# A change to a kernel

A Trainium2 kernel in raw Bass. Each change is traced through the code before it is run; then its result is given, and at the end why.

## The inputs

The reference program's inputs, by name, type and shape:

~~~text
x: float32 [128, 128, 256]
adj: int32 [128, 128, 128]
L0_gnn_W: float32 [256, 256]
L0_gnn_a_src: float32 [4, 64]
L0_gnn_a_dst: float32 [4, 64]
L1_gnn_weight: float32 [3, 256, 256]
L1_gnn_w_ih: float32 [768, 256]
L1_gnn_w_hh: float32 [768, 256]
L1_gnn_b_ih: float32 [768]
L1_gnn_b_hh: float32 [768]
L2_gnn_adj: float32 [1]
L2_gnn_weight: float32 [4, 256, 256]
L2_gnn_bias: float32 [256]
L3_gnn_W: float32 [256, 256]
L3_gnn_a: float32 [1, 512]
~~~

## The kernel

This version passes the check below. Parts that the changes do not touch are left out, as marked.

~~~python
from contextlib import ExitStack
import concourse.bass as bass
from concourse import mybir
F32 = mybir.dt.float32
F32R = mybir.dt.float32r
I32 = mybir.dt.int32
ALU = mybir.AluOpType
ACT = mybir.ActivationFunctionType
AX_X, AX_XY = mybir.AxisListType.X, mybir.AxisListType.XY
P = 128
MASKED = 1.0e30
EPS = 1.0e-5
ALPHA = 0.2
# ... lines 14 to 25 stand in the diff
    "gru_agg": ("light",), "gru_turn": ("light",), "gru_fin": ("light", "yf"),
    "prep_hh": ("prep",), "prep_ih": ("prep",), "prep_wl": ("prep",), "prep_w3": ("prep",), "prep_mul": ("prep",),
# ... lines 28 to 34 stand in the diff
    if name == "att_xt" and not blocked(*a):
        out.append("light")
    if name == "att_wh":
# ... lines 38 to 50 left out
    if name == "att_norm" and a[0] == "pre" and (a[1] % 2 == 1 or a[1] == 0):
        out.append("x1")
    return out
HALF = """
att_pv(post,-3,1)
# ... lines 56 to 68 stand in the diff
        rel_h1(-2,1)  att_exp(pre,1,0)  gru_turn(-1,1,1)
gru_r(0,0,1)  att_norm(post,-3,1)  rel_y1(-2,1)  att_spread(pre,1,1,0)  att_scores(post,-2,0,0)
# ... lines 71 to 85 stand in the diff
gru_in(-1,2,1)  att_pt(pre,1,1,0)  att_pt(pre,1,1,1)  post_load(-1,0)  gru_n(-1,2,1)  att_norm(pre,1,0)  att_rows(post,-2,1)
        att_spread(post,-2,1,0)
gru_agg(0,1,0)
gru_agg(0,1,1)  att_pv(pre,1,1)  att_exp(pre,1,1)  gru_new(-1,2,1)  att_res(pre,1,1)
gru_hn(0,1,0)
gru_rzh(0,1,0)  gru_fin(-1,0)  att_norm(pre,1,1)  rel_bias(-1,0)
# ... lines 92 to 223 left out
gru_in(-1,2,1)  gru_n(-1,2,1)  rel_y1(-2)  gru_new(-1,2,1)  att_prob(post,-3)  att_pt(post,-3,0)  rel_rest(-2)  gru_fin(-1,0)
        att_pv(post,-3)  gru_norm(-1,0)  post_load(-1)  rel_bias(-1)  rel_norm(-2)  rel_adjt(-1)  att_xt(post,-2)
        rel_mask(-1)  att_exp(post,-3)  att_res(post,-3)  att_wh(post,-2,0)  rel_h1(-1)  att_wh(post,-2,1)
        att_direct(post,-2,0)  att_store(post,-4)  rel_y1(-1)  rel_rest(-1)  att_prob(post,-2)  att_pt(post,-2,0)
        att_pv(post,-2)  att_norm(post,-3)  rel_norm(-1)  att_xt(post,-1)  att_exp(post,-2)  att_store(post,-3)
        att_res(post,-2)  att_wh(post,-1,0)  att_wh(post,-1,1)  att_direct(post,-1,0)  att_norm(post,-2)  att_prob(post,-1)
        att_pt(post,-1,0)  att_pv(post,-1)  att_exp(post,-1)  att_store(post,-2)  att_res(post,-1)  att_norm(post,-1)
        att_store(post,-1)
# ... lines 232 to 237 stand in the diff
    for word in text.split():
        name, args = word[:-1].split("(")
        steps.append((name,) + tuple(a if a in ("pre", "post") else int(a) for a in args.split(",") if a))
    return steps
def placed(step, t, halves):
    name, a = step[0], step[1:]
    kind, a = (a[:1], a[1:]) if name.startswith("att") else ((), a)
    k = t + a[0]
    if name.startswith("gru"):
# ... lines 247 to 253 stand in the diff
    def from_end(step):
        name, a = step[0], step[1:]
        at = 1 if name.startswith("att") else 0
        return (name,) + a[:at] + (a[at] + (halves if name.startswith("gru") else 2 * halves - 2),) + a[at + 1:]
    first, last = steps_of(FIRST), [from_end(s) for s in steps_of(LAST)]
# ... lines 259 to 273 left out
def bass_gnn_stack(nc, x, adj, L0_gnn_W, L0_gnn_a_src, L0_gnn_a_dst, L1_gnn_weight, L1_gnn_w_ih,
                   L1_gnn_w_hh, L1_gnn_b_ih, L1_gnn_b_hh, L2_gnn_adj, L2_gnn_weight, L2_gnn_bias,
                   L3_gnn_W, L3_gnn_a, out):
    B, N, D = x.shape
    R = L2_gnn_weight.shape[0]
    H0, F0 = L0_gnn_a_src.shape
    C = D // P
    G3 = 3 * D
    NL = L1_gnn_weight.shape[0]
    HALVES, UNITS = B // 4 + 1, B // 2
    assert N == P and C == 2 and B % 8 == 0 and HALVES >= 10 and R == 4 and NL == 3
    order = program_order(HALVES)
# ... lines 286 to 290 left out
    with ExitStack() as ctx:
        def sb(name, shape, dt=F32):
            return ctx.enter_context(nc.sbuf_tensor(name, shape, dt))
        def sem(name):
            return ctx.enter_context(nc.semaphore(name))
        psum = ctx.enter_context(nc.psum_tensor("psum", [P, 8, 512], F32))
        ident = sb("ident", [P, P])
# ... lines 298 to 313 left out
        with ExitStack() as early:
# ... lines 315 to 323 left out
            parts = [tmp(f"part{i}", [P, B // SCANS, N], I32) for i in range(SLOTS["scan"])]
        g_hn = [sb(f"g_hn{c}", [P, 512]) for c in range(2)]
        g_r, g_n = sb("g_r", [P, 512]), sb("g_n", [P, 512])
# ... lines 327 to 333 stand in the diff
        y_t[1] = sb("y_t1", [P, 2, D])
        x3 = [sb(f"x3{i}", [P, 2, D]) for i in range(SLOTS["x3"])]
        out_t, last_hn = sb("out_t", [P, 2, D]), sb("last_hn", [P, 2 * D])
        last_cells = [sb(f"last_{what}0", [P, 2, P]) for what in ("scores", "turned")]
        x1[0], ht[0], y_t[0] = sb("x10", [P, 4, D]), sb("ht0", [P, C, 4 * P]), sb("y_t0", [P, 2, D])
        adj_i = [sb(f"adj_i{i}", [P, 2, P], I32) for i in range(2)]
        xs = [sb(f"x_blocks{i}", [P, C, 2 * P]) for i in range(SLOTS["xs"])]
# ... lines 341 to 345 left out
        moments = [sb(f"moments{i}", [P, 2, 2]) for i in range(4)]
# ... lines 347 to 353 stand in the diff
        edges = [sb(f"edges{b}", [P, 4, P]) for b in range(2)]
        ht_h = [sb(f"ht_h{b}", [P, C, 4 * P], F32R) for b in range(2)]
        ht_l = [sb(f"ht_l{b}", [P, C, 4 * P], F32R) for b in range(2)]
        hn = sb("hn", [P, 4, D])
# ... lines 358 to 363 stand in the diff
                self.w_h, self.w_l = w_h, w_l
                cells = heads if heads > 1 else 2
                self.pen = [sb(f"{name}_pen{i}", [P, 2, P]) for i in range(SLOTS[kind + "_pen"])]
# ... lines 367 to 374 left out
                self.kept = [nc.dram_tensor(f"{name}_kept{i}", (2, heads, P), F32, kind="Internal").ap() for i in range(2)]
                self.xt_psum = sem("%s_xt_psum" % name)
                self.xt_high = sem("%s_xt_high" % name)
# ... lines 378 to 395 left out
                self.y_ready = sem("%s_y_ready" % name)
# ... lines 397 to 410 stand in the diff
        s_hr_ps, s_hr, s_yr_ps, s_yr = sem("hr_psum"), sem("hr_ready"), sem("rest_psum"), sem("rest_added")
        s_x3, s_outn, s_out = sem("x3_ready"), sem("out_ready"), sem("out_stored")
# ... lines 413 to 420 left out
        s_rested = sem("relations_added")
# ... lines 422 to 430 left out
        s_part = [sem(f"part_loaded{i}") for i in range(SLOTS["scan"])]
        s_scan, s_top, s_top_ps, s_others = sem("parts_scanned"), sem("tops_joined"), sem("top_turned"), sem("others_ready")
        block = ctx.enter_context(nc.Block())
        LIGHT, PREP = psum[:, 0:4, :], psum[:, 4:8, :]
        PIECES = [s for s in order if s[0] in ("prep_hh", "prep_ih", "prep_wl", "prep_w3", "prep_mul")]
        def prepped(eng, *step):
            eng.wait_ge(s_prep_lo, PIECES.index(step) + 1)
# ... lines 438 to 463 left out
        def ring(resource, *step):
            n = uses[(resource,) + step]
            return n % SLOTS[resource], n // SLOTS[resource]
# ... lines 467 to 472 stand in the diff
        def scores_slot(kind, u, q):
            return slot(kind + "_t", "att_spread" if u in ROWED[kind] else "att_direct", kind, u, q)
# ... lines 475 to 477 left out
        def after(eng, semaphore, value):
            if value > 0:
                eng.wait_ge(semaphore, value)
        def stand(eng):
            eng.sem_inc(s_stood, 1)
        def last_read(resource, name, *a):
            if name.startswith("att"):
                kind, u, q = a[0], a[1], a[2] if len(a) > 2 else 0
                L = LAY[kind]
                return {
                    ("light", "att_xt"): (L.xt_low, u + 1), ("light", "att_wh"): (L.wh_ready, 2 * u + q + 1),
                    ("rows", "att_rows"): (L.rows_kept, u in ROWED[kind] and 64 * (rowed(kind, u) + 1)),
                    ("light", "att_direct"): (L.shifted, scores_done(L, u, q)), (kind + "_t", "att_direct"): (L.pt_psum, L.qs * u + q + 1),
                    ("light", "att_pt"): (L.pt_ready, L.qs * u + q + 1), ("light", "att_pv"): (L.hn_ready, u + 1),
                    ("xt", "att_xt"): (L.wh_psum, 2 * u + 2), ("wh", "att_wh"): (L.pv_psum, u + 1),
                    (kind + "_t", "att_spread"): (L.pt_psum, L.qs * u + q + 1), (kind + "_pt", "att_pt"): (L.pv_psum, u + 1),
                    (kind + "_hn", "att_pv"): (L.y_ready, u + 1),
# ... lines 495 to 511 stand in the diff
                }[resource, name], a[0] + 1
            if name == "gru_load":
                return s_edges, a[0] + 1
            if name == "gru_turn0":
                return s_ht0_l, 2 * a[0] + a[1] + 1
            if name == "gru_agg":
# ... lines 518 to 528 left out
        def take(eng, resource, *step):
            n = uses[(resource,) + step]
            if n >= SLOTS[resource]:
                eng.wait_ge(*last_read(resource, *takers[resource][n - SLOTS[resource]]))
            return n % SLOTS[resource]
# ... lines 534 to 537 left out
        def t_slots(kind, u):
            return [(scores_slot(kind, u, q if kind == "pre" else 0), h if kind == "pre" else q, q, h)
                    for q in range(2) for h in range(LAY[kind].heads)]
        @block.sync
        def _(sp):
# ... lines 543 to 558 stand in the diff
            def load_first():
                sp.dma_start(w0_raw[:], L0_gnn_W.rearrange("(c p) o -> p c o", p=P)).then_inc(s_w0, 16)
            def load_hh():
                sp.dma_start(hh_raw[:], L1_gnn_w_hh.rearrange("(m p) d -> p m d", p=P)).then_inc(s_hh, 16)
            def load_ih():
                sp.dma_start(ih_raw[:], L1_gnn_w_ih.rearrange("(m p) d -> p m d", p=P)).then_inc(s_ih, 16)
            def load_wl():
                sp.dma_start(wl_raw[:], L1_gnn_weight.rearrange("l (c p) e -> p l c e", p=P)).then_inc(s_wl, 16)
            def load_rest():
                sp.dma_start(w3_raw[:], L3_gnn_W.rearrange("(o p) i -> p o i", p=P)).then_inc(s_rest, 16)
                sp.dma_start(wr1_raw[:], L2_gnn_weight[0].rearrange("(c p) o -> p c o", p=P)).then_inc(s_rest, 16)
                sp.dma_start(wrs[:], L2_gnn_weight[1:R].rearrange("r (c p) o -> p r c o", p=P)).then_inc(s_rest, 16)
            def scan(n):
                i = take(sp, "scan", "scan", n)
                size = B // SCANS
                sp.dma_start(parts[i][:], adj[n * size:(n + 1) * size].rearrange("g n m -> n g m")).then_inc(s_part[i], 16)
            def att_rows(kind, u):
                L, i = LAY[kind], slot("rows", "att_rows", kind, u)
                n = rowed(kind, u)
                sp.wait_ge(L.rows_ready, n + 1)
                for spread in L.spread:
                    after(sp, spread, 16 * (n - 1))
                for b in range(P // TURN):
                    rows = score_rows[i][(b + 1) * TURN - L.heads:(b + 1) * TURN]
                    sp.dma_start(L.kept[n % 2][:, :, b * TURN:(b + 1) * TURN].rearrange("q h n -> h q n"), rows).then_inc(L.rows_kept, 16)
            def att_spread(kind, u, q):
                L, i = LAY[kind], rowed(kind, u) % 2
                ti = take(sp, kind + "_t", "att_spread", kind, u, q)
                sp.wait_ge(L.rows_kept, 64 * (rowed(kind, u) + 1))
                n = L.heads if kind == "pre" else 2
# ... lines 589 to 595 stand in the diff
            mm, turn = nc.tensor.matmul, nc.tensor.transpose
            any_other = None
# ... lines 598 to 601 left out
            def flag():
                i = take(pe, "light", "flag")
                pe.wait_ge(s_top, 1)
                turn(LIGHT[0:1, i, 0:P], top[:], ident[:]).then_inc(s_top_ps, 1)
# ... lines 606 to 643 left out
            def att_xt(kind, u):
# ... lines 645 to 647 left out
                if kind == "pre":
                    if u == 0:
                        pe.wait_ge(s_id, 1)
                    xi, rounds = ring("x", "pre_load", u)
                    pe.wait_ge(s_x[xi], 16 * (rounds + 1))
                    src = x_in[xi]
                else:
                    pe.wait_ge(s_x3, u + 1)
# ... lines 656 to 659 left out
                last.then_inc(L.xt_psum, 1)
            def att_wh(kind, u, q):
# ... lines 662 to 669 left out
            def att_direct(kind, u, q):
# ... lines 671 to 678 left out
            def att_pt(kind, u, q):
                L, i = LAY[kind], take(pe, "light", "att_pt", kind, u, q)
                cells = [s for s in t_slots(kind, u) if kind == "post" or s[2] == q]
                pe.wait_ge(L.prob, 2 * L.heads * u + (L.heads * (q + 1) if kind == "pre" else 2))
                for k, (ti, at, _, _) in enumerate(cells):
                    last = turn(LIGHT[:, i, k * P:(k + 1) * P], L.scores[ti][:, at, :], ident[:])
                last.then_inc(L.pt_psum, 1)
            def att_pv(kind, u):
                L, i = LAY[kind], take(pe, "light", "att_pv", kind, u)
                w = slot("wh", "att_wh", kind, u, 0)
                pe.wait_ge(L.pt_ready, L.qs * (u + 1))
                for q in range(2):
                    for h in range(L.heads):
                        pi = slot(kind + "_pt", "att_pt", kind, u, q if kind == "pre" else 0)
                        at = (q * L.heads + h) * L.f
# ... lines 694 to 705 stand in the diff
                    for q in range(2):
                        last = mm(dst[:, (2 * c + q) * P:(2 * c + q + 1) * P], x2[b][:, at + q, c * P:(c + 1) * P], mask[:, q, :], start=True, stop=True)
                return last
            def rel_h1(u):
                i = take(pe, "light", "rel_h1", u)
                pe.wait_ge(s_x2, u + 1)
                pe.wait_ge(s_mt1, u + 1)
                neighbours(LIGHT[:, i, :], u, mt1).then_inc(s_h1_ps, 1)
            def rel_y1(u):
# ... lines 715 to 723 left out
            def rel_rest(u):
# ... lines 725 to 727 left out
                with pe.If(any_other > 0):
                    for r in range(2, R + 1):
                        n = (R - 1) * u + r - 1
                        pe.wait_ge(s_mtr, n)
                        if r > 2:
                            pe.wait_ge(s_yr, n + -1)
                        neighbours(LIGHT[:, i, :], u, mtr).then_inc(s_hr_ps, 1)
# ... lines 735 to 746 left out
            def gru_agg(k, l, c):
                i = take(pe, "light", "gru_agg", k, l, c)
                if l == 0:
                    pe.wait_ge(s_x1, units(k)[-1] + 1)
                    pe.wait_ge(s_edges, k + 1)
# ... lines 752 to 766 left out
            def gru_hn(k, l, c):
# ... lines 768 to 775 left out
            def gru_rzh(k, l, c):
                after(pe, s_r, half_of_turn(k, l, c) - 1)
                accumulate(R_PS[:, nodes_of(k)], gate_terms(rows_of(0, c), whh_h, whh_l, ht_h[k % 2], ht_l[k % 2], nodes_of(k)), True, False)
                after(pe, s_z, half_of_turn(k, l, c) - 1)
                accumulate(Z_PS[:, nodes_of(k)], gate_terms(rows_of(1, c), whh_h, whh_l, ht_h[k % 2], ht_l[k % 2], nodes_of(k)), True, False)
# ... lines 781 to 784 left out
            def gru_z(k, l, c):
                accumulate(Z_PS[:, nodes_of(k)], gate_terms(rows_of(1, c), wc_h[:, l], wc_l[:, l], ag_h, ag_l, nodes_of(k)), False, True).then_inc(s_pz, 1)
            def gru_in(k, l, c):
                after(pe, s_t2, half_of_turn(k, l, c) - 1)
                accumulate(IN_PS[:, nodes_of(k)], gate_terms(rows_of(2, c), wc_h[:, l], wc_l[:, l], ag_h, ag_l, nodes_of(k)), True, True).then_inc(s_pi, 1)
# ... lines 790 to 795 left out
            def gru_turn(k, l, hf):
                pe.wait_ge(s_hnew, half_of_turn(k, l, 1))
                turn_back(take(pe, "light", "gru_turn", k, l, hf), k, hf, s_nd_ps)
            def gru_fin(k, hf):
                pe.wait_ge(s_hnew, half_of_turn(k, NL - 1, 1))
# ... lines 801 to 807 stand in the diff
        def _(act):
            f = nc.scalar.activation
# ... lines 810 to 822 left out
            def prep_first():
                act.wait_ge(s_w0, 16)
                f(w0_h[:, :, 0:D], w0_raw[:], ACT.Copy).then_inc(s_first_hi, 1)
                act.wait_ge(s_first_pr, 4)
                f(w0_h[:, :, D:D + 2 * H0], aug0[:], ACT.Copy).then_inc(s_first_hi, 1)
            def prep_last():
                act.wait_ge(s_rest, 48)
                f(wr1_h[:], wr1_raw[:], ACT.Copy).then_inc(s_last_hi, 1)
                prepped(act, "prep_w3")
                f(w3_h[:, :, 0:D], w3T[:], ACT.Copy).then_inc(s_last_hi, 1)
                act.wait_ge(s_last_pr, 4)
                f(w3_h[:, :, D:D + 2], aug3[:], ACT.Copy).then_inc(s_last_hi, 1)
            def high(dst, src, *step, scale=1.0):
                act.wait_ge(s_prep_ps, PIECES.index(step) + 1)
                f(dst, src, ACT.Copy, scale=scale).then_inc(s_prep_hi, 1)
# ... lines 838 to 844 left out
            def prep_w3():
                high(w3T[:, 0, :], PREP[:, slot("prep", "prep_w3"), 0:D], "prep_w3")
            def prep_mul(l, j):
                i = slot("prep", "prep_mul", l, j)
                high(columns(wc_h[:, l], j), bank_columns(i, j), "prep_mul", l, j)
            def att_xt(kind, u):
# ... lines 851 to 857 stand in the diff
                    src = LIGHT[:, slot("light", "att_xt", kind, u), :]
                f(xt_h[:].rearrange("p c n -> p (c n)"), src, ACT.Copy).then_inc(L.xt_high, 1)
            def att_wh(kind, u, q):
                L, i = LAY[kind], slot("light", "att_wh", kind, u, q)
                if q == 0:
                    take(act, "wh", "att_wh", kind, u, 0)
                w = slot("wh", "att_wh", kind, u, 0)
                act.wait_ge(L.wh_psum, 2 * u + q + 1)
                f(wh[w][:, q, 0:L.cols], LIGHT[:, i, 0:L.cols], ACT.Copy).then_inc(L.wh_ready, 1)
            def att_direct(kind, u, q):
# ... lines 868 to 870 left out
                act.wait_ge(L.sc_psum, DIRECT[kind].index((u, q)) + 1)
# ... lines 872 to 875 left out
            def att_scores(kind, u, q):
                L = LAY[kind]
                w = slot("wh", "att_wh", kind, u, 0)
                ti = slot(kind + "_t", "att_spread", kind, u, q)
                act.wait_ge(L.spread[q], 16 * (rowed(kind, u) + 1))
                cells = [(q, h) for h in range(L.heads)] if kind == "pre" else [(0, 0), (1, 0)]
                for k, (g, h) in enumerate(cells):
                    f(L.scores[ti][:, k, :], L.scores[ti][:, k, :], ACT.Identity, bias=wh[w][:, g, D + h:D + h + 1]).then_inc(L.shifted, 1)
            def att_prob(kind, u):
                L = LAY[kind]
                after(act, L.inv_ready, u)
                for ti, at, q, h in t_slots(kind, u):
                    if at == 0:
                        act.wait_ge(L.masked, L.qs * u + (q if L.qs == 2 else 0) + 1)
                    f(L.scores[ti][:, at, :], L.scores[ti][:, at, :], ACT.Exp, bias=L.low[ti][:, at:at + 1], scale=-1.0,
                      accum_out=L.sum[:, q, h:h + 1]).then_inc(L.prob, 1)
            def att_pt(kind, u, q):
                if kind == "pre" and q == 1:
                    return
                L, i = LAY[kind], slot("light", "att_pt", kind, u, q)
                pi = take(act, kind + "_pt", "att_pt", kind, u, q)
                act.wait_ge(L.pt_psum, L.qs * u + q + 1)
                n = L.heads if kind == "pre" else 2
                f(L.turned[pi][:, 0:n, :].rearrange("p h n -> p (h n)"), LIGHT[:, i, 0:n * P], ACT.Copy).then_inc(L.pt_ready, 1)
            def att_exp(kind, u):
                L = LAY[kind]
# ... lines 902 to 912 stand in the diff
                act.wait_ge(s_h1_ps, u + 1)
                f(h1_h[:].rearrange("p c n -> p (c n)"), LIGHT[:, i, :], ACT.Copy).then_inc(s_h1h, 1)
            def rel_rest(u):
                i = slot("light", "rel_rest", u)
                with act.If(any_other > 0):
                    for r in range(2, R + 1):
                        act.wait_ge(s_hr_ps, (R - 1) * u + r - 1)
                        f(hr_t[:].rearrange("p c n -> p (c n)"), LIGHT[:, i, :], ACT.Copy).then_inc(s_hr, 1)
            def gru_turn0(k, c):
                i = slot("light", "gru_turn0", k, c)
                act.wait_ge(s_turn_ps, 2 * k + c + 1)
                f(ht[k % 2][:, c, nodes_of(k)], LIGHT[:, i, nodes_of(k)], ACT.Copy).then_inc(s_ht0, 1)
            def gru_agg(k, l, c):
                i = slot("light", "gru_agg", k, l, c)
                if c == 0:
                    take(act, "agg", "gru_agg", k, l, c)
                act.wait_ge(s_ag_ps, half_of_turn(k, l, c))
                f(ag_h[:, c, nodes_of(k)], LIGHT[:, i, nodes_of(k)], ACT.Copy).then_inc(s_ag_h, 1)
            def gru_hn(k, l, c):
                if k == 0 and l == 0:
                    act.wait_ge(s_bias, 4)
                act.wait_ge(s_ph, half_of_turn(k, l, c))
                after(act, s_n, half_of_turn(k, l, c) - 2)
                f(g_hn[c][:, nodes_of(k)], HN_PS[:, nodes_of(k)], ACT.Identity, bias=bias_hn[:, c:c + 1]).then_inc(s_hnb, 1)
# ... lines 937 to 940 left out
            def gru_z(k, l, c):
                act.wait_ge(s_pz, half_of_turn(k, l, c))
                f(g_z[c][:, nodes_of(k)], Z_PS[:, nodes_of(k)], ACT.Tanh, bias=bias_rz[:, 2 + c:3 + c], scale=0.5).then_inc(s_z, 1)
            def gru_n(k, l, c):
                act.wait_ge(s_t2, half_of_turn(k, l, c))
                after(act, s_hnew, half_of_turn(k, l, c) - 1)
                f(g_n[:, nodes_of(k)], g_hn[c][:, nodes_of(k)], ACT.Tanh, bias=bias_in[:, c:c + 1]).then_inc(s_n, 1)
            def gru_turn(k, l, hf):
                i = slot("light", "gru_turn", k, l, hf)
                if hf == 0 or k == 0:
                    take(act, "nodes", "gru_turn", k, l, hf)
                act.wait_ge(s_nd_ps, turned_back(k, l, hf))
                f(hn[:, 2 * hf:2 * hf + 2, :].rearrange("p q d -> p (q d)"), LIGHT[:, i, :], ACT.Copy).then_inc(s_nd, 1)
# ... lines 954 to 958 left out
            def rel_norm(u):
                take(act, "x3", "rel_norm", u)
                scale_rows(2, u, x3[slot("x3", "rel_norm", u)], s_x3)
            def gru_norm(k, hf):
                u = 2 * k - 1 + hf
                after(act, s_rested, u - 3)
                scale_rows(3, u, x2[k % 2][:, 2 * hf:2 * hf + 2, :], s_x2)
            def att_store(kind, u):
                act.wait_ge(s_outn, u + 1)
# ... lines 968 to 974 stand in the diff
        def _(dve):
            tt, stt, ts = nc.vector.tensor_tensor, nc.vector.scalar_tensor_tensor, nc.vector.tensor_scalar
# ... lines 977 to 981 left out
            def scan(n):
                i, rounds = ring("scan", "scan", n)
                dve.wait_ge(s_part[i], 16 * (rounds + 1))
                nc.vector.tensor_reduce(tops[:, n:n + 1], parts[i][:], AX_XY, ALU.max).then_inc(s_scan, 1)
            def flag():
# ... lines 987 to 989 left out
                nc.vector.tensor_reduce(topT[:], LIGHT[0:1, slot("light", "flag"), 0:P], AX_X, ALU.max).then_inc(s_top, 1)
                dve.wait_ge(s_top, 2)
                ts(others[:], topT[:], 2.0, None, ALU.is_ge).then_inc(s_others, 1)
# ... lines 993 to 1019 left out
            def prep_hh(j):
                i = slot("prep", "prep_hh", j)
                dve.wait_ge(s_prep_hi, PIECES.index(("prep_hh", j)) + 1)
                stt(columns(whh_l, j), bank_columns(i, j), 1.0 if j < C else 0.5, columns(whh_h, j).bitcast(F32),
                    ALU.mult, ALU.subtract).then_inc(s_prep_lo, 1)
            def rest(dst, src, *step):
                dve.wait_ge(s_prep_hi, PIECES.index(step) + 1)
# ... lines 1027 to 1033 left out
            def prep_mul(l, j):
                i = slot("prep", "prep_mul", l, j)
                dve.wait_ge(s_prep_hi, PIECES.index(("prep_mul", l, j)) + 1)
                tt(columns(wc_l[:, l], j), bank_columns(i, j), columns(wc_h[:, l], j).bitcast(F32), ALU.subtract).then_inc(s_prep_lo, 1)
            def prep_bias():
                dve.wait_ge(s_rows, 80)
                tt(bias_rz[:], bi[:, 0:4], bh[:, 0:4], ALU.add).then_inc(s_bias, 1)
                ts(bias_hn[:], bh[:, 4:6], 0.5, None, ALU.mult).then_inc(s_bias, 1)
                nc.vector.tensor_copy(bias_in[:], bi[:, 4:6]).then_inc(s_bias, 1)
                dve.wait_ge(s_bias, 1)
                ts(bias_rz[:], bias_rz[:], 0.5, None, ALU.mult).then_inc(s_bias, 1)
# ... lines 1045 to 1052 stand in the diff
                    src = LIGHT[:, slot("light", "att_xt", kind, u), :]
                dve.wait_ge(L.xt_high, u + 1)
                tt(xt_l[:].rearrange("p c n -> p (c n)"), src, xt_h[:].rearrange("p c n -> p (c n)").bitcast(F32),
                   ALU.subtract).then_inc(L.xt_low, 1)
            def att_rows(kind, u):
# ... lines 1058 to 1061 left out
                nc.vector.transpose(score_rows[r][:], wh[w][:, :, end - TURN:end]).then_inc(L.rows_ready, 1)
            def att_scores(kind, u, q):
# ... lines 1064 to 1070 left out
                dve.wait_ge(L.pen_ready, u + 1)
# ... lines 1072 to 1079 left out
            def att_pt(kind, u, q):
                if kind == "post" or q == 0:
                    return
                L, i = LAY[kind], slot("light", "att_pt", kind, u, q)
                pi = take(dve, kind + "_pt", "att_pt", kind, u, q)
                dve.wait_ge(L.pt_ready, 2 * u + 1)
                dve.wait_ge(L.pt_psum, 2 * u + q + 1)
                nc.vector.tensor_copy(L.turned[pi][:].rearrange("p h n -> p (h n)"), LIGHT[:, i, :]).then_inc(L.pt_ready, 1)
            def att_pv(kind, u):
# ... lines 1089 to 1097 left out
            def row_moments(yi, uses):
# ... lines 1099 to 1104 left out
                if yi >= 2:
                    dve.wait_ge(s_mom[yi], uses * 2 + 2)
                    ts(shift[yi][:], moments[yi][:, :, 0], -1.0, None, ALU.mult).then_inc(s_minus[yi], 1)
# ... lines 1108 to 1112 left out
            def att_res(kind, u):
# ... lines 1114 to 1122 left out
            def att_norm(kind, u):
                yi = Y_OF[kind]
                if kind == "pre":
                    k, at = half_of(u), 2 * place_of(u)
                    if u == units(k)[0]:
                        take(dve, "x1", "att_norm", kind, u)
                    normalise(yi, u, x1[k % 3][:, at:at + 2, :], s_x1)
# ... lines 1130 to 1135 stand in the diff
                tt(h1_l[:].rearrange("p c n -> p (c n)"), LIGHT[:, i, :], h1_h[:].rearrange("p c n -> p (c n)").bitcast(F32),
                   ALU.subtract).then_inc(s_h1l, 1)
            def rel_y1(u):
                i = slot("light", "rel_y1", u)
                take(dve, "yr", "rel_y1", u)
# ... lines 1141 to 1143 left out
                tt(y_t[yi][:], LIGHT[:, i, :].rearrange("p (q d) -> p q d", q=2), x2_b[:], ALU.add).then_inc(s_rel_y, 1)
            def rel_rest(u):
                i = slot("light", "rel_rest", u)
                dve.wait_ge(s_rel_y, u + 1)
                stand(dve)
                with dve.If(any_other > 0):
                    for r in range(2, R + 1):
                        n = (R - 1) * u + r - 1
                        dve.wait_ge(s_yr_ps, n)
                        tt(y_t[2][:], LIGHT[:, i, :].rearrange("p (q d) -> p q d", q=2), y_t[2][:], ALU.add).then_inc(s_yr, 1)
                        dve.wait_ge(s_yr, n)
                        stand(dve)
                dve.sem_inc(s_rested, 1)
                row_moments(2, u)
            def gru_turn0(k, c):
# ... lines 1159 to 1162 left out
                tt(ht_l[k % 2][:, c, nodes_of(k)], LIGHT[:, i, nodes_of(k)], ht_h[k % 2][:, c, nodes_of(k)].bitcast(F32), ALU.subtract).then_inc(s_ht0_l, 1)
            def gru_agg(k, l, c):
                i = slot("light", "gru_agg", k, l, c)
                dve.wait_ge(s_ag_h, half_of_turn(k, l, c))
                tt(ag_l[:, c, nodes_of(k)], LIGHT[:, i, nodes_of(k)], ag_h[:, c, nodes_of(k)].bitcast(F32), ALU.subtract).then_inc(s_ag_l, 1)
            def gru_z(k, l, c):
                dve.wait_ge(s_hnb, half_of_turn(k, l, c))
                dve.wait_ge(s_r, half_of_turn(k, l, c))
                stt(g_hn[c][:, nodes_of(k)], g_r[:, nodes_of(k)], 1.0, g_hn[c][:, nodes_of(k)], ALU.add, ALU.mult).then_inc(s_t1, 1)
            def gru_in(k, l, c):
                n = half_of_turn(k, l, c)
                dve.wait_ge(s_t1, n)
                dve.wait_ge(s_pi, n)
                tt(g_hn[c][:, nodes_of(k)], IN_PS[:, nodes_of(k)], g_hn[c][:, nodes_of(k)], ALU.add).then_inc(s_t2, 1)
            def gru_new(k, l, c):
                n = half_of_turn(k, l, c)
                dve.wait_ge(s_d, n)
                dve.wait_ge(s_z, n)
                stt(ht[k % 2][:, c, nodes_of(k)], g_z[c][:, nodes_of(k)], 1.0, ht[k % 2][:, c, nodes_of(k)], ALU.add, ALU.mult).then_inc(s_e, 1)
                dve.wait_ge(s_e, n)
                dve.wait_ge(s_n, n)
                stt(ht[k % 2][:, c, nodes_of(k)], ht[k % 2][:, c, nodes_of(k)], 0.5, g_n[:, nodes_of(k)], ALU.mult, ALU.add).then_inc(s_hnew, 1)
            def gru_split(k, l):
                dve.wait_ge(s_hnew, half_of_turn(k, l, 1))
                nc.vector.tensor_copy(ht_h[k % 2][:, :, nodes_of(k)], ht[k % 2][:, :, nodes_of(k)]).then_inc(s_ht_h, 1)
            def gru_fin(k, hf):
                i = slot("light", "gru_fin", k, hf)
                take(dve, "yf", "gru_fin", k, hf)
                yi = 3
                dve.wait_ge(s_fin_ps, 2 * k + hf)
                tt(y_t[yi][:], LIGHT[:, i, :].rearrange("p (q d) -> p q d", q=2), x1[k % 3][:, 2 * hf:2 * hf + 2, :], ALU.add).then_inc(s_fin_y, 1)
                dve.wait_ge(s_fin_y, 2 * k + hf)
# ... lines 1195 to 1201 stand in the diff
        @block.gpsimd
        def _(pool):
            ts, tt = nc.gpsimd.tensor_scalar, nc.gpsimd.tensor_tensor
            any_other = None
            nc.gpsimd.memset(ident[:], 0.0).then_inc(s_id0, 1)
# ... lines 1207 to 1214 left out
                any_other = pool.value_load(others[0:1, 0:1], min_val=0, max_val=1)
            def load(u, kind):
# ... lines 1217 to 1226 stand in the diff
            def one_over_deviation(yi, uses):
                pool.wait_ge(s_mom[yi], uses * 2 + 2)
                stand(pool)
                ts(rstd[yi][:], moments[yi][:, :, 1], EPS, None, ALU.add).then_inc(s_eps[yi], 1)
# ... lines 1231 to 1235 left out
                    tt(shift[yi][:], shift[yi][:], rstd[yi][:], ALU.mult).then_inc(s_shift[yi], 1)
            def rel_mask(u):
# ... lines 1238 to 1244 stand in the diff
                        n = (R - 1) * u + r - 1
                        if r > 2:
                            pool.wait_ge(s_hr_ps, n + -1)
# ... lines 1248 to 1254 stand in the diff
                take(pool, "x2s", "rel_bias", u)
                b, at = half_of(u) % 2, 2 * place_of(u)
# ... lines 1257 to 1260 left out
            def gru_load(k):
                pool.wait_ge(s_adjg, 16 * (k + 1))
                if k >= 2:
                    pool.wait_ge(s_ag_ps, half_of_turn(k - 2, NL - 1, 1))
                stand(pool)
                ts(edges[k % 2][:, graphs(k), :], adj_g[:, graphs(k), :], 0, 1, ALU.is_equal, ALU.is_lt).then_inc(s_edges, 1)
            def gru_split(k, l):
                pool.wait_ge(s_ht_h, 2 * k + l + 1)
                tt(ht_l[k % 2][:, :, nodes_of(k)], ht[k % 2][:, :, nodes_of(k)], ht_h[k % 2][:, :, nodes_of(k)].bitcast(F32), ALU.subtract).then_inc(s_ht_l, 1)
            def gru_n(k, l, c):
                n = half_of_turn(k, l, c)
                pool.wait_ge(s_n, n)
                tt(ht[k % 2][:, c, nodes_of(k)], ht[k % 2][:, c, nodes_of(k)], g_n[:, nodes_of(k)], ALU.subtract).then_inc(s_d, 1)
# ... lines 1274 to 1296 left out
~~~

## The check

Each version is built for the chip and then run in the instruction-level simulator with its race detector on. The run must end, and the outputs must be finite and agree with the reference within bounds. A version can fail by a data race, a semaphore race, a deadlock, NaN or inf, wrong values, a read of memory that it has not written, or a refusal by the build. The simulator fills memory that was never written with NaN and refuses most reads of bytes that still belong to an earlier tile. The race detector takes semaphore waits and drains, with what follows from them, as order. Queue order serves between TensorE's matmuls and transposes, except in the row-tile case below; on another engine it does not order a compute instruction's write after an earlier compute instruction's read, whatever the distance. It also counts as data races, when nothing orders them, two engines on one PSUM bank and 32-partition quadrant, reads included; two matmuls from different row tiles of one tiling mode into one bank and quadrant; and two Pool instructions in which different Q7 cores both read or both write the same 16 partitions, the cores being counted from each operand's start partition. A wait on an engine's compute instruction covers its earlier compute instructions. Most reads of SBUF or PSUM bytes last written under another tensor's name are refused, padding included.

## Change 1, to the kernel above

~~~diff
--- before.py
+++ after.py
@@ -14,12 +14,12 @@
 SLOTS = {"light": 4, "adj": 2, "x": 2, "xt": 1, "wh": 2,
          "pre_pen": 1, "rows": 2, "pre_t": 2, "pre_pt": 2, "pre_hn": 1, "pre_y": 1,
          "post_pen": 2, "post_t": 1, "post_pt": 1, "post_hn": 1, "post_y": 1, "x2s": 1, "h1": 1, "mt": 1, "adjt": 2, "x3": 2, "xs": 2,
-         "adjg": 1, "nodes": 1, "agg": 1, "prep": 4, "scan": 3, "adjf": 1, "out": 1, "yr": 1, "yf": 1, "x1": 3}
+         "adjg": 1, "nodes": 1, "agg": 1, "prep": 4, "scan": 3, "adjb": 1, "out": 1, "yr": 1, "yf": 1, "x1": 3}
 TAKES = {
-    "pre_load": ("adj", "x", "pre_pen"), "post_load": ("adj", "post_pen", "adjf"),
-    "att_xt": ("xt",), "x_blocks": ("xs",), "att_direct": ("light",),
+    "pre_load": ("adj", "x", "pre_pen"), "post_load": ("adj", "post_pen", "adjb"),
+    "att_xt": ("xt",), "x_blocks": ("xs",), "x3_blocks": ("xs",), "att_direct": ("light",),
     "att_pt": ("light",), "att_pv": ("light",),
-    "rel_adjt": ("light", "adjt"), "rel_bias": ("x2s",), "rel_mask": ("mt",),
+    "rel_adjt": ("adjt",), "rel_bias": ("x2s",), "rel_mask": ("mt",),
     "rel_h1": ("light", "h1"), "rel_y1": ("light", "yr"),
     "rel_rest": ("light",), "rel_norm": ("x3",),
     "gru_load": ("adjg",), "gru_turn0": ("light",),
@@ -28,7 +28,7 @@
     "scan": ("scan",), "flag": ("light",),
 }
 def blocked(kind, u):
-    return kind == "pre" and u >= BLOCKED
+    return u >= BLOCKED if kind == "pre" else u < POST_BLOCKED
 def takes(step):
     name, a = step[0], step[1:]
     out = list(TAKES.get(name, ()))
@@ -56,13 +56,13 @@
 gru_z(-1,1,1)  att_exp(post,-3,1)
 gru_in(-1,1,1)
 gru_agg(0,0,0)
-gru_agg(0,0,1)  att_spread(pre,1,0,0)  att_spread(pre,1,0,1)  att_store(post,-3,0)  rel_norm(-2,0)  att_res(post,-3,1)
-        att_scores(pre,1,0,0)  att_scores(pre,1,0,1)  pre_load(1,1)
+gru_agg(0,0,1)  att_spread(pre,1,0,0)  att_spread(pre,1,0,1)  att_store(post,-3,0)  rel_norm(-2,0)  x3_keep(-2,0)  att_res(post,-3,1)
+        att_scores(pre,1,0,0)  att_scores(pre,1,0,1)  pre_load(1,1)  x3_blocks(-2,0)
 gru_hn(0,0,0)
-gru_rzh(0,0,0)  gru_n(-1,1,1)  att_xt(post,-2,0)
+gru_rzh(0,0,0)  gru_n(-1,1,1)
 gru_r(0,0,0)  att_prob(pre,1,0)  rel_adjt(-2,1)
 gru_z(0,0,0)
-gru_in(0,0,0)
+gru_in(0,0,0)  att_xt(post,-2,0)
 gru_hn(0,0,1)  att_pt(pre,1,0,0)  att_wh(post,-2,0,0)  gru_new(-1,1,1)  gru_split(-1,1)  att_pt(pre,1,0,1)
         att_wh(post,-2,0,1)  att_rows(post,-2,0)  att_spread(post,-2,0,0)  att_xt(pre,1,1)  rel_mask(-2,1)  gru_n(0,0,0)
 gru_rzh(0,0,1)  gru_turn(-1,1,0)  att_pv(pre,1,0)  gru_new(0,0,0)  att_wh(pre,1,1,0)  att_wh(pre,1,1,1)  att_rows(pre,1,1)
@@ -71,15 +71,16 @@
 gru_z(0,0,1)  rel_rest(-2,1)
 gru_in(0,0,1)
 gru_agg(-1,2,0)  att_prob(post,-2,0)  att_res(pre,1,0)  att_store(post,-3,1)  gru_n(0,0,1)  rel_norm(-2,1)
+        x3_keep(-2,1)
 gru_agg(-1,2,1)
-gru_hn(-1,2,0)  att_pt(post,-2,0,0)
-gru_rzh(-1,2,0)  att_xt(post,-2,1)  gru_new(0,0,1)  gru_split(0,0)  att_pv(post,-2,0)  att_spread(pre,1,1,1)
+gru_hn(-1,2,0)  att_pt(post,-2,0,0)  x3_blocks(-2,1)
+gru_rzh(-1,2,0)  gru_new(0,0,1)  gru_split(0,0)  att_pv(post,-2,0)  att_spread(pre,1,1,1)
         att_scores(pre,1,1,0)  att_scores(pre,1,1,1)
 gru_r(-1,2,0)
-gru_z(-1,2,0)  att_wh(post,-2,1,0)  att_wh(post,-2,1,1)  att_exp(post,-2,0)  att_prob(pre,1,1)  x_blocks(2,0)  pre_load(2,0)
+gru_z(-1,2,0)  att_exp(post,-2,0)  att_prob(pre,1,1)  att_xt(post,-2,1)  x_blocks(2,0)  pre_load(2,0)
         gru_n(-1,2,0)
 gru_in(-1,2,0)
-gru_hn(-1,2,1)  gru_turn(0,0,0)  gru_turn(0,0,1)  gru_load(1)
+gru_hn(-1,2,1)  gru_turn(0,0,0)  gru_turn(0,0,1)  gru_load(1)  att_wh(post,-2,1,0)  att_wh(post,-2,1,1)
 gru_rzh(-1,2,1)  att_res(post,-2,0)  gru_new(-1,2,0)
 gru_r(-1,2,1)
 gru_z(-1,2,1)
@@ -232,6 +233,7 @@
 """
 SCANS = 32
 BLOCKED = 6
+POST_BLOCKED = 59
 TURN = 32
 def steps_of(text):
     steps = []
@@ -247,7 +249,7 @@
         gone = name in ("gru_turn", "gru_fin", "gru_norm") and (k, a[-1]) in ((0, 0), (halves - 1, 1))
         return [] if gone or not 0 <= k < halves else [(name, k) + a[1:]]
     u = 2 * k - 1 + a[1]
-    if name == "x_blocks" and not blocked("pre", u):
+    if name == "x_blocks" and not blocked("pre", u) or name in ("x3_keep", "x3_blocks") and not blocked("post", u):
         return []
     return [(name,) + kind + (u,) + a[2:]] if 0 <= u < 2 * halves - 2 else []
 def program_order(halves):
@@ -327,7 +329,7 @@
         g_z = [sb(f"g_z{c}", [P, 512]) for c in range(2)]
         x2 = [sb(f"x2{b}", [P, 4, D]) for b in range(2)]
         ht = [None, sb("ht1", [P, C, 4 * P])]
-        adj_t = [sb(f"adj_t{i}", [P, 2 * P]) for i in range(SLOTS["adjt"])]
+        adj_t = [sb(f"adj_t{i}", [P, 2 * P], I32) for i in range(SLOTS["adjt"])]
         hr_t = sb("hr_t", [P, C, 2 * P])
         y_t = [None, None] + [sb(f"y_t{i}", [P, 2, D]) for i in (2, 3)]
         x1 = [None] + [sb(f"x1{i}", [P, 4, D]) for i in (1, 2)]
@@ -347,7 +349,7 @@
         rstd = [sb(f"rstd{i}", [P, 2]) for i in range(4)]
         shift = {i: sb(f"shift{i}", [P, 2]) for i in (2, 3)}
         x2_b = sb("x2_b", [P, 2, D])
-        adj_f = sb("adj_f", [P, 2, P])
+        adj_b = sb("adj_b", [P, 2 * P], I32)
         mt1, mtr = sb("mt1", [P, 2, P]), sb("mtr", [P, 2, P])
         h1_h, h1_l = sb("h1_h", [P, C, 2 * P], F32R), sb("h1_l", [P, C, 2 * P], F32R)
         adj_g = sb("adj_g", [P, 4, P], I32)
@@ -358,6 +360,7 @@
         ag_h, ag_l = sb("ag_h", [P, C, 4 * P], F32R), sb("ag_l", [P, C, 4 * P], F32R)
         score_rows = [sb(f"score_rows{i}", [P, 2, TURN]) for i in range(SLOTS["rows"])]
         Y_OF = {"pre": 0, "post": 1}
+        x3_kept = [nc.dram_tensor(f"x3_kept{i}", (2, P, D), F32, kind="Internal").ap() for i in range(2)]
         class Layer:
             def __init__(self, kind, name, heads, w_h, w_l):
                 self.heads, self.f, self.cols, self.qs = heads, D // heads, D + 2 * heads, 2 if heads > 1 else 1
@@ -397,14 +400,15 @@
                 self.pen_ready = sem("%s_pen_ready" % name)
         LAY = {"pre": Layer("pre", "first", H0, w0_h, w0_l), "post": Layer("post", "last", 1, w3_h, w3_l)}
         s_x = [sem(f"x_loaded{i}") for i in range(2)]
+        s_x3_kept = sem("x3_kept_landed")
         s_xs, s_xturned = [sem(f"x_blocks_loaded{i}") for i in range(2)], sem("x_turned")
         s_adj = [sem(f"adj_loaded{i}") for i in range(2)]
-        s_adjg, s_edges, s_adjf = sem("adjg_loaded"), sem("edges_ready"), sem("adjf_ready")
+        s_adjg, s_edges, s_adjb = sem("adjg_loaded"), sem("edges_ready"), sem("adj_blocks_loaded")
         s_stats, s_mom, s_eps, s_rstd = ([sem(f"{n}{i}") for i in range(4)]
                                          for n in ("stats_ready", "moments_ready", "eps_added", "rstd_ready"))
         s_minus, s_shift = ({i: sem(f"{n}{i}") for i in (2, 3)} for n in ("minus_ready", "shift_ready"))
         s_x1, s_x2 = sem("x1_ready"), sem("x2_ready")
-        s_adjt_ps, s_adjt, s_mt1, s_mtr = sem("adjt_psum"), sem("adjt_ready"), sem("mask1_ready"), sem("maskr_ready")
+        s_adjt, s_mt1, s_mtr = sem("adjt_ready"), sem("mask1_ready"), sem("maskr_ready")
         s_x2b = sem("x2_biased")
         s_h1_ps, s_h1h, s_h1l = sem("h1_psum"), sem("h1_high"), sem("h1_low")
         s_y_ps, s_rel_y = sem("rel_psum"), sem("rel_y_ready")
@@ -467,6 +471,7 @@
         def slot(resource, *step):
             return ring(resource, *step)[0]
         ROWED = {kind: [s[2] for s in order if s[:2] == ("att_rows", kind)] for kind in ("pre", "post")}
+        TURNED = [s[1:] for s in order if s[0] == "att_xt" and blocked(*s[1:])]
         DIRECT = {kind: [s[2:] for s in order if s[:2] == ("att_direct", kind)] for kind in ("pre", "post")}
         def rowed(kind, u):
             return ROWED[kind].index(u)
@@ -495,17 +500,17 @@
                     ("pre_y", "att_exp"): (s_x1, u + 1), ("post_y", "att_exp"): (s_outn, u + 1),
                     ("out", "att_norm"): (s_out, 16 * (u + 1)), ("x1", "att_norm"): (s_fin_y, units(half_of(u))[-1] + 1),
                 }[resource, name]
-            if name == "x_blocks":
-                return s_xturned, a[0] - BLOCKED + 1
+            if name in ("x_blocks", "x3_blocks"):
+                return s_xturned, TURNED.index(("pre" if name == "x_blocks" else "post", a[0])) + 1
             if name == "pre_load":
                 return {"adj": (LAY["pre"].pen_ready, a[0] + 1), "x": (LAY["pre"].min_ready, a[0] + 1),
                         "pre_pen": (LAY["pre"].masked, 2 * a[0] + 2)}[resource]
             if name == "post_load":
-                return {"adj": (LAY["post"].pen_ready, a[0] + 1), "adjf": (s_adjt_ps, a[0] + 1),
+                return {"adj": (LAY["post"].pen_ready, a[0] + 1), "adjb": (s_adjt, a[0] + 1),
                         "post_pen": (LAY["post"].masked, a[0] + 1)}[resource]
             if name.startswith("rel"):
                 return {
-                    ("light", "rel_adjt"): s_adjt, ("adjt", "rel_adjt"): s_rested, ("x2s", "rel_bias"): s_rel_y,
+                    ("adjt", "rel_adjt"): s_rested, ("x2s", "rel_bias"): s_rel_y,
                     ("mt", "rel_mask"): s_h1_ps, ("light", "rel_h1"): s_h1l, ("h1", "rel_h1"): s_y_ps,
                     ("light", "rel_y1"): s_rel_y, ("yr", "rel_y1"): s_x3, ("light", "rel_rest"): s_rested,
                     ("x3", "rel_norm"): LAY["post"].min_ready,
@@ -543,16 +548,32 @@
             def load_adj(name, u):
                 i = take(sp, "adj", name, u)
                 sp.dma_start(adj_i[i][:], adj[2 * u:2 * u + 2].rearrange("g n m -> n g m")).then_inc(s_adj[i], 16)
+            def post_load(u):
+                load_adj("post_load", u)
+                take(sp, "adjb", "post_load", u)
+                blocks = adj[2 * u:2 * u + 2].rearrange("g (b i) (f j) -> f i (g b) j", i=TURN, j=TURN)
+                for f in range(P // TURN):
+                    sp.dma_start(adj_b[f * TURN:(f + 1) * TURN].rearrange("i (m j) -> i m j", j=TURN), blocks[f]).then_inc(s_adjb, 16)
             def pre_load(u):
                 load_adj("pre_load", u)
                 i = take(sp, "x", "pre_load", u)
                 sp.dma_start(x_in[i][:], x[2 * u:2 * u + 2].rearrange("g n d -> n g d")).then_inc(s_x[i], 16)
+            def load_blocks(i, blocks):
+                for f in range(P // TURN):
+                    sp.dma_start(xs[i][f * TURN:(f + 1) * TURN].rearrange("i c (m j) -> i c m j", j=TURN),
+                                 blocks[f].rearrange("i c g b j -> i c (g b) j")).then_inc(s_xs[i], 16)
+            def x3_keep(u):
+                sp.wait_ge(s_x3, u + 1)
+                after(sp, LAY["post"].xt_high, u - 1)
+                sp.dma_start(x3_kept[u % 2].rearrange("g n d -> n g d"), x3[slot("x3", "rel_norm", u)][:]).then_inc(s_x3_kept, 16)
+            def x3_blocks(u):
+                i = take(sp, "xs", "x3_blocks", u)
+                sp.wait_ge(s_x3_kept, 16 * (u + 1))
+                load_blocks(i, x3_kept[u % 2].rearrange("g (b i) (c f j) -> f i c g b j", i=TURN, f=P // TURN, j=TURN))
             def x_blocks(u):
                 i = take(sp, "xs", "x_blocks", u)
-                blocks = x[2 * u:2 * u + 2].rearrange("g (b i) (c f j) -> c f i g b j", i=TURN, f=P // TURN, j=TURN)
-                for c in range(C):
-                    for g in range(P // TURN):
-                        sp.dma_start(xs[i][g * TURN:(g + 1) * TURN, c, :], blocks[c, g].rearrange("i g b j -> i (g b) j")).then_inc(s_xs[i], 16)
+                blocks = x[2 * u:2 * u + 2].rearrange("g (b i) (c f j) -> f i c g b j", i=TURN, f=P // TURN, j=TURN)
+                load_blocks(i, blocks)
             def gru_load(k):
                 take(sp, "adjg", "gru_load", k)
                 sp.dma_start(adj_g[:, graphs(k), :], adj[2 * units(k)[0]:2 * units(k)[-1] + 2].rearrange("g n m -> n g m")).then_inc(s_adjg, 16)
@@ -589,7 +610,7 @@
                 kept = L.kept[i][q:q + 1].rearrange("a h n -> a (h n)") if kind == "pre" else L.kept[i].rearrange("q h n -> h (q n)")
                 sp.dma_start(L.scores[ti][:, 0:n, :].rearrange("p h n -> p (h n)"), kept.broadcast_to([P, n * P])).then_inc(L.spread[q], 16)
             walk(sp, {"att_rows": att_rows, "att_spread": att_spread, "load_first": load_first, "load_hh": load_hh, "load_ih": load_ih, "load_wl": load_wl, "load_rest": load_rest,
-                      "scan": scan, "pre_load": pre_load, "x_blocks": x_blocks, "post_load": lambda u: load_adj("post_load", u), "gru_load": gru_load})
+                      "scan": scan, "pre_load": pre_load, "x_blocks": x_blocks, "x3_keep": x3_keep, "x3_blocks": x3_blocks, "post_load": post_load, "gru_load": gru_load})
             sp.wait_ge(s_out, 16 * UNITS)
         @block.tensor
         def _(pe):
@@ -694,12 +715,6 @@
                         last = mm(LIGHT[:, i, at:at + L.f], L.turned[pi][:, h if kind == "pre" else q, :],
                                   wh[w][:, q, h * L.f:(h + 1) * L.f], start=True, stop=True)
                 last.then_inc(L.pv_psum, 1)
-            def rel_adjt(u):
-                i = take(pe, "light", "rel_adjt", u)
-                pe.wait_ge(s_adjf, u + 1)
-                for q in range(2):
-                    last = turn(LIGHT[:, i, q * P:(q + 1) * P], adj_f[:, q, :], ident[:])
-                last.then_inc(s_adjt_ps, 1)
             def neighbours(dst, u, mask):
                 b, at = half_of(u) % 2, 2 * place_of(u)
                 for c in range(C):
@@ -801,7 +816,7 @@
                 turn_back(take(pe, "light", "gru_fin", k, hf), k, hf, s_fin_ps)
             walk(pe, {"learn": learn, "flag": flag, "prep_hh": prep_hh, "prep_ih": prep_ih, "prep_wl": prep_wl,
                       "prep_w3": prep_w3, "prep_mul": prep_mul, "att_xt": att_xt, "att_wh": att_wh, "att_direct": att_direct, "att_pt": att_pt, "att_pv": att_pv,
-                      "rel_adjt": rel_adjt, "rel_h1": rel_h1, "rel_y1": rel_y1, "rel_rest": rel_rest,
+                      "rel_h1": rel_h1, "rel_y1": rel_y1, "rel_rest": rel_rest,
                       "gru_turn0": gru_turn0, "gru_agg": gru_agg, "gru_hn": gru_hn, "gru_rzh": gru_rzh, "gru_r": gru_r,
                       "gru_z": gru_z, "gru_in": gru_in, "gru_turn": gru_turn, "gru_fin": gru_fin})
         @block.scalar
@@ -851,7 +866,7 @@
                 L = LAY[kind]
                 take(act, "xt", "att_xt", kind, u)
                 if blocked(kind, u):
-                    act.wait_ge(s_xturned, u - BLOCKED + 1)
+                    act.wait_ge(s_xturned, TURNED.index((kind, u)) + 1)
                     src = xt_f[:].rearrange("p c n -> p (c n)")
                 else:
                     act.wait_ge(L.xt_psum, u + 1)
@@ -902,11 +917,6 @@
                 take(act, kind + "_y", "att_exp", kind, u)
                 act.wait_ge(L.hn_ready, u + 1)
                 f(y_t[Y_OF[kind]][:].rearrange("p q d -> p (q d)"), L.hn[:], ACT.Exp).then_inc(L.ex_ready, 1)
-            def rel_adjt(u):
-                i = slot("light", "rel_adjt", u)
-                ai = take(act, "adjt", "rel_adjt", u)
-                act.wait_ge(s_adjt_ps, u + 1)
-                f(adj_t[ai][:], LIGHT[:, i, 0:2 * P], ACT.Copy).then_inc(s_adjt, 1)
             def rel_h1(u):
                 i = slot("light", "rel_h1", u)
                 take(act, "h1", "rel_h1", u)
@@ -968,7 +978,7 @@
                 act.dma_start(out[2 * u:2 * u + 2].rearrange("g n d -> n g d"), out_t[:]).then_inc(s_out, 16)
             walk(act, {"learn": learn, "prep_first": prep_first, "prep_last": prep_last, "prep_hh": prep_hh, "prep_ih": prep_ih,
                        "prep_wl": prep_wl, "prep_w3": prep_w3, "prep_mul": prep_mul, "att_store": att_store, "att_xt": att_xt, "att_wh": att_wh, "att_direct": att_direct, "att_scores": att_scores, "att_prob": att_prob, "att_pt": att_pt, "att_exp": att_exp,
-                       "rel_adjt": rel_adjt, "rel_h1": rel_h1, "rel_rest": rel_rest,
+                       "rel_h1": rel_h1, "rel_rest": rel_rest,
                        "gru_turn0": gru_turn0, "gru_agg": gru_agg, "gru_hn": gru_hn, "gru_r": gru_r, "gru_z": gru_z,
                        "gru_n": gru_n, "gru_turn": gru_turn, "rel_norm": rel_norm, "gru_norm": gru_norm})
         @block.vector
@@ -1045,8 +1055,8 @@
             def att_xt(kind, u):
                 L = LAY[kind]
                 if blocked(kind, u):
-                    i, rounds = ring("xs", "x_blocks", u)
-                    dve.wait_ge(s_xs[i], 128 * (rounds + 1))
+                    i, rounds = ring("xs", "x_blocks" if kind == "pre" else "x3_blocks", u)
+                    dve.wait_ge(s_xs[i], 64 * (rounds + 1))
                     nc.vector.transpose(xt_f[:], xs[i][:]).then_inc(s_xturned, 1)
                     src = xt_f[:].rearrange("p c n -> p (c n)")
                 else:
@@ -1130,6 +1140,10 @@
                 else:
                     take(dve, "out", "att_norm", kind, u)
                     normalise(yi, u, out_t, s_outn)
+            def rel_adjt(u):
+                ai = take(dve, "adjt", "rel_adjt", u)
+                dve.wait_ge(s_adjb, 64 * (u + 1))
+                nc.vector.transpose(adj_t[ai][:], adj_b[:]).then_inc(s_adjt, 1)
             def rel_h1(u):
                 i = slot("light", "rel_h1", u)
                 dve.wait_ge(s_h1h, u + 1)
@@ -1195,7 +1209,7 @@
                 row_moments(3, 2 * k - 1 + hf)
             walk(dve, {"learn": learn, "scan": scan, "flag": flag, "prep_first": prep_first, "prep_last": prep_last, "prep_hh": prep_hh,
                        "prep_ih": prep_ih, "prep_wl": prep_wl, "prep_w3": prep_w3, "prep_mul": prep_mul, "prep_bias": prep_bias, "att_xt": att_xt, "att_rows": att_rows, "att_scores": att_scores, "att_direct": att_scores, "att_pt": att_pt, "att_pv": att_pv,
-                       "att_res": att_res, "att_norm": att_norm, "rel_h1": rel_h1, "rel_y1": rel_y1,
+                       "att_res": att_res, "att_norm": att_norm, "rel_adjt": rel_adjt, "rel_h1": rel_h1, "rel_y1": rel_y1,
                        "rel_rest": rel_rest, "gru_turn0": gru_turn0,
                        "gru_agg": gru_agg, "gru_z": gru_z, "gru_in": gru_in, "gru_new": gru_new, "gru_split": gru_split,
                        "gru_fin": gru_fin})
@@ -1217,10 +1231,6 @@
                 L = LAY[kind]
                 i, rounds = ring("adj", kind + "_load", u)
                 pool.wait_ge(s_adj[i], 16 * (rounds + 1))
-                if kind == "post":
-                    take(pool, "adjf", "post_load", u)
-                    stand(pool)
-                    nc.gpsimd.tensor_copy(adj_f[:], adj_i[i][:]).then_inc(s_adjf, 1)
                 pi = take(pool, kind + "_pen", kind + "_load", u)
                 stand(pool)
                 ts(L.pen[pi][:], adj_i[i][:], 0, MASKED, ALU.is_le, ALU.mult).then_inc(L.pen_ready, 1)
@@ -1238,7 +1248,7 @@
                 take(pool, "mt", "rel_mask", u)
                 pool.wait_ge(s_adjt, u + 1)
                 stand(pool)
-                ts(mt1[:].rearrange("p q n -> p (q n)"), adj_t[slot("adjt", "rel_adjt", u)][:], 1.0, None, ALU.is_equal).then_inc(s_mt1, 1)
+                ts(mt1[:].rearrange("p q n -> p (q n)"), adj_t[slot("adjt", "rel_adjt", u)][:], 1, None, ALU.is_equal).then_inc(s_mt1, 1)
             def rel_rest(u):
                 with pool.If(any_other > 0):
                     for r in range(2, R + 1):
@@ -1248,7 +1258,7 @@
                         else:
                             pool.wait_ge(s_h1_ps, u + 1)
                         stand(pool)
-                        ts(mtr[:].rearrange("p q n -> p (q n)"), adj_t[slot("adjt", "rel_adjt", u)][:], float(r), None, ALU.is_equal).then_inc(s_mtr, 1)
+                        ts(mtr[:].rearrange("p q n -> p (q n)"), adj_t[slot("adjt", "rel_adjt", u)][:], r, None, ALU.is_equal).then_inc(s_mtr, 1)
                     pool.wait_ge(s_hr_ps, n)
                 one_over_deviation(2, u)
             def rel_bias(u):
~~~

### Trace

1. Hunks, in the diff's order.
 - SLOTS/TAKES: tag "adjf" becomes "adjb" (1 slot). `x3_blocks` takes "xs" (2 slots). `rel_adjt` no longer takes "light".
 - `blocked` now covers post units `u < POST_BLOCKED`, with 59.
 - HALF gains `x3_keep` and `x3_blocks`, and moves `att_xt(post,-2,*)` and `att_wh(post,-2,1,*)`.
 - `placed` drops the new steps for unblocked units.
 - `adj_t` becomes I32, and `adj_b` [P, 256] I32 replaces `adj_f`.
 - DRAM `x3_kept` pair is added, with `s_x3_kept`; `s_adjb` replaces `s_adjf`; `s_adjt_ps` goes.
 - TURNED gives the index into `s_xturned`; `last_read` is updated.
 - SP: `post_load`, `load_blocks`, `x3_keep` and `x3_blocks`; `x_blocks` goes from 8 DMAs to 4.
 - PE and ACT lose `rel_adjt`, and DVE gains it as a 32x32-block transpose.
 - ACT `att_xt` uses TURNED; DVE `att_xt` waits in multiples of 64.
 - Pool loses the `adj_f` copy; its mask compares take int scalars.

2. Adjacency path. `post_load(u)` does `take(sp, "adjb", ...)`, waiting `s_adjt >= u`, then issues four DMAs of 16. DVE waits `s_adjb >= 64*(u+1)`: 64 at u=0, 128 at u=1. Can DMAs of two units share the count? No: unit u's DMAs start only after `rel_adjt(u-1)` has transposed, and that waited for all 64*u. Each f writes partitions 32f to 32f+31, all 256 columns, so every byte is written. Block (g,b) of strip f lands at column block m=4g+b, so the transpose gives `adj_t[f*32+j, g*128+b*32+i] = adj[g, b*32+i, f*32+j]`, the layout PE made before. Closed by the formula.

3. Masks. `ts(mt1..., adj_t..., 1, None, ALU.is_equal)` on Pool reads int32 and writes fp32. `gru_load` already has `ts(edges..., adj_g..., 0, 1, ALU.is_equal, ALU.is_lt)` on int32, so the operand kinds are ones this engine already takes. Small integers compare exactly in fp32. `adj_t` reuse waits `s_rested`, now on DVE; the Pool readers of unit u-2 finish before the PE matmuls that lead to `s_rested`, as before, except `rel_rest` under its If, where the `s_mtr` waits of PE cover it.

4. `x3_keep`/`x3_blocks`. keep(u) waits `s_x3 >= u+1` and post `xt_high >= u-1`, so `xt_high` of u-2 is done. That high copy followed the transpose, which followed the load of `x3_kept[u%2]`; the DRAM overwrite is ordered. In HALF the SP order is keep(-2,0), blocks(-2,0), keep(-2,1), blocks(-2,1). Each blocks waits `16*(u+1)` before the next keep, so `s_x3_kept` never has two transfers in flight. The x3 slot's reader: `("x3","rel_norm")` waits post `min_ready`, whose place is left out; `att_res` and the turning of unit u come after keep(u), so that wait plausibly covers it.

5. The xs ring, half t=10: x(22) from earlier, x3(15), x3(16), x(23). x3(16) needs x(22) turned: `att_xt(pre,1,1)` is unit 22 and precedes `x3_blocks(-2,1)`. x(23) needs x3(15) turned: `att_xt(post,-2,0)` stands earlier. TURNED is in program order, which is DVE's order, so the counts agree. Each slot's semaphore rises 64 per round, matching four DMAs.

6. `xt_f` is one buffer, now shared by pre and post. Does anything order a transpose after DVE's own earlier subtract, which reads `xt_f`? Between `att_xt(post,-2,0)` and `att_xt(pre,1,1)` stands `att_rows(post,-2,0)`, reading `wh` that depends on `xt_low`. Between pre(1,1) and post(-2,1) stands `att_rows(pre,1,1)`; after that `att_rows(post,-2,1)` stands before the half's tail. ACT's read is covered by DVE's `wait_ge(L.xt_high, u + 1)`. No race shows; the exact waits in DVE `att_rows` are left out.

7. Which post units are not blocked? With 2*halves-2 units, LAST adds that amount: `att_xt(post,-2)` and `att_xt(post,-1)` are the last two. No `x3_blocks` is added to LAST, so those units must be unblocked; with 64 units they are 62 and 63, and 59 to 63 form the unblocked tail. The value 59 = 64-5 fits a LAST that begins at unit -5, since `att_xt(post,-2,0)` at t=31 is 57 and at t=32 would be 59. B is 128, from the printed shape of x.

8. Now the counter for an unblocked unit. ACT has
 `else: act.wait_ge(L.xt_psum, u + 1)`,
 unchanged. The increment is PE's `last.then_inc(L.xt_psum, 1)`, at the end of the transposes. For pre, unblocked units are 0 to 5, the first ones, so unit u is transpose number u+1 and the wait is met. For post, the unblocked ones are the last. Does PE raise `xt_psum` for blocked units 0 to 58?
 `takes` adds "light" only when `not blocked(*a)`, so a blocked unit owns no PSUM slot, and `take(pe, "light", ...)` would find no `uses` entry for it. PE therefore cannot run the transposes whose last instruction carries the increment. The head of PE `att_xt` (three lines) is left out; an early return for blocked units is what its shape requires. A bare increment there would be needed to save the count, and the formerly blocked pre units, all after the unblocked ones, had no use for it.

9. Running it: at u=59 PE makes the first post transposes and `xt_psum` becomes 1. ACT waits for 60. Units 60 to 63 could bring it to 5 at most, and PE's `att_wh(post,59,0)` needs `xt_low`, which needs `xt_high` from the stuck ACT. DVE stops at `dve.wait_ge(L.xt_high, 60)`. Nothing else raises `xt_psum` in the printed code. With another unit count above 59 the same gap of 59 remains.

10. Remaining places. `xt_high` and `xt_low` are raised for every unit, blocked or not, so their u+1 counts hold. `s_xturned` is indexed by TURNED, so that counter was converted; `xt_psum` was not. The removed `s_adjt_ps` and `s_adjf` have no printed waiter left. The DMA patterns in `load_blocks` merge (g b), since g's step is 4 of b's; four dims at most, with j contiguous.

11. Weighing. The adjacency, DRAM and ring changes close on their waits. The wait on `xt_psum` for the first unblocked post unit asks for 60 where about 1 can arrive, on every schedule; only an unseen increment in the left-out head of PE `att_xt` would avert it. The forecast is a hang in the tail, with ACT, DVE and PE waiting on one another.

Verdict before the run: it deadlocks (chance of passing: 9 in 100).

### Result

The version deadlocked.

~~~text
DeadlockException: Deadlock detected!
simulate(): machine quiescent with 33 timeline(s) still parked — deadlock:
  core 0 I-21084: parked on SemWait { wait: SyncWait { sync_type: semaphore, id: 125, ant_name: Some("last_xt_low"), wait_mode: sem_ge_imm, wait_value: Some(60), wait_reg: None }, receive_overhead_ns: 29 }
  core 0 I-2968: parked on SemWait { wait: SyncWait { sync_type: semaphore, id: 178, ant_name: Some("adjt_ready"), wait_mode: sem_ge_imm, wait_value: Some(62), wait_reg: None }, receive_overhead_ns: 0 }
  core 0 I-29737: parked on SemWait { wait: SyncWait { sync_type: semaphore, id: 123, ant_name: Some("last_xt_psum"), wait_mode: sem_ge_imm, wait_value: Some(60), wait_reg: None }, receive_overhead_ns: 8 }
  core 0 I-41820: parked on SemWait { wait: SyncWait { sync_type: 
~~~

## Trying a fix

Steps 8 and 9 found it: the parked wait on `last_xt_psum` for 60 is ACT's `u + 1` at post unit 59, the first unit whose turning raises it. `last_xt_low` at 60 and `adjt_ready` at 62 likely stall behind it; the fourth entry is cut.

~~~diff
--- before.py
+++ after.py
@@ -870,5 +870,5 @@
                     src = xt_f[:].rearrange("p c n -> p (c n)")
                 else:
-                    act.wait_ge(L.xt_psum, u + 1)
+                    act.wait_ge(L.xt_psum, u + 1 if kind == "pre" else u + 1 - POST_BLOCKED)
                     src = LIGHT[:, slot("light", "att_xt", kind, u), :]
                 f(xt_h[:].rearrange("p c n -> p (c n)"), src, ACT.Copy).then_inc(L.xt_high, 1)
~~~

Post unit 59 now waits for 1, unit 60 for 2 and so on, one per transpose group that PE runs; pre keeps `u + 1`, since its unblocked units come first. `xt_high` and `xt_low` still rise for every unit. The remaining risk is the tail, never executed before: a second fault there, or another reader of `xt_psum` in a left-out line. The printed counts close, so a pass is likely. Chance of passing: 88 in 100.

The patched version passed the check.

The run confirms the count: with `u + 1 - POST_BLOCKED` the tail runs to its end and the outputs agree; the patched version was not run on a chip. The patch cures the fault and gives up no overlap and no part of the change. The printed code shows no other wait on `xt_psum` to mend. That the parks on `last_xt_low` and `adjt_ready` followed from this one was a guess at left-out lines; the pass agrees with it.

## Why change 1 failed

The deciding rule comes from the code: a wait must ask for a count that its increments can reach. Before the change `blocked` was true only for pre units from 6 on. PE turned every post unit, and the unblocked pre units came first, so the unit's number plus one was the right count for both kinds. A chip would hang too (not run there): the Trainium skill's page "Debugging Trainium Hangs" names unsatisfiable semaphore waits as a cause.

The trace in hindsight. Steps 8 and 9 decided it, and they hold. The message settles the doubt of step 8: the left-out head of PE `att_xt` does not raise `xt_psum` for every blocked unit. The pass of the patched version, whose waits start from 1 at unit 59, agrees with a head that raises it for no blocked post unit. That unit 59 is the first unblocked one follows from the printed `u < POST_BLOCKED` with 59.

Some steps rested on left-out lines: step 4 on where `min_ready` is raised ("plausibly covers it"), step 5 on where unit 22's `x_blocks` stands, step 6 on DVE `att_rows`, step 7 on most of LAST. The patched version passed with those lines, which clears them in the simulator; a chip was not run.

To carry over. When a change takes some units off a path that raises a semaphore, recount every wait on that semaphore that uses the unit's number. A count that held while the skipped units came last fails once skipped units come before units that still raise the semaphore.
